# A change to a kernel

A Trainium2 kernel in Tile for eight cores. Each change is traced through the code before it is run; then its result is given, and at the end why.

## The inputs

From the reference program:

~~~python
kernel_name = 'mk_adaln_ffn_d1_seqx_r8_42eab4'
~~~

The reference program's inputs, by name, type and shape, before any split over the cores:

~~~text
x: bfloat16 [64, 32, 512]
cond_128: bfloat16 [64, 128]
L0_cond_W0: bfloat16 [128, 128]
L0_cond_b0: bfloat16 [128]
L0_cond_W1: bfloat16 [128, 128]
L0_cond_b1: bfloat16 [128]
L0_cond_W2: bfloat16 [128, 8]
L0_cond_b2: bfloat16 [8]
L0_cond_weight: bfloat16 [8, 32, 32, 1]
L0_cond_bias_k: bfloat16 [8, 32]
L0_ffn_gate_w: bfloat16 [512, 8]
L0_ffn_up_w: bfloat16 [512, 1024]
L0_ffn_down_w: bfloat16 [1024, 512]
L0_ffn_fc1_w: bfloat16 [512, 256]
L0_ffn_fc2_w: bfloat16 [256, 512]
L0_ffn_expert_w: bfloat16 [256, 256]
L0_ffn_ln_gamma: bfloat16 [512]
L0_ffn_ln_beta: bfloat16 [512]
~~~

## The kernel

This version passes the check below.

~~~python
import concourse.bass as bass
import concourse.tile as tile
from concourse import mybir
from concourse.libnrt import (
    PhysicalAddress,
    get_dma_mask_from_physical,
    logical_to_physical_core_id,
)
BF = mybir.dt.bfloat16
F32 = mybir.dt.float32
ALU = mybir.AluOpType
ACTF = mybir.ActivationFunctionType
AX = mybir.AxisListType
EPS = 1e-5
ARMS = 256
ALL, LEFT, RIGHT = slice(0, 512), slice(0, 256), slice(256, 512)
ZCOLS = ((slice(0, 384), slice(384, 512)), (slice(0, 256),), (slice(0, 256),))
LANDINGS = (
    (((1, 3), LEFT), ((3, 6), LEFT), ((1, 3), RIGHT), ((3, 6), RIGHT), ((6, 7), ALL), ((7, 8), ALL)),
    (((1, 3), ALL), ((3, 6), ALL), ((6, 8), ALL)),
    (((1, 3), ALL), ((3, 6), ALL), ((6, 8), ALL)),
)
FIRST = [sum(len(n) for n in LANDINGS[:w]) for w in range(4)]
def input_shard_spec() -> dict[str, tuple]:
    eight = ("core_a", "core_b", "hbm")
    return {"x": (eight, None, None), "cond_128": (eight, None)}
def _root(arm):
    lg = arm.logical - arm.logical % 8
    phys = logical_to_physical_core_id(lg, arm.node_id_4, trn_type="TRN2")
    mask = get_dma_mask_from_physical(int(arm) % 128, phys)
    return PhysicalAddress.from_phys(phys), mask
def _arriving(ranks):
    p0 = logical_to_physical_core_id(0, 0, trn_type="TRN2")
    masks = [get_dma_mask_from_physical(logical_to_physical_core_id(k, 0, trn_type="TRN2"), p0) for k in ranks]
    return sum(bin(m).count("1") for m in masks)
def kernel(tc: tile.TileContext, ins: dict, outs: list) -> None:
    nc = tc.nc
    with (
        tc.tile_pool(name="w", bufs=1) as wp,
        tc.tile_pool(name="s", bufs=1) as sp,
        tc.tile_pool(name="ps_a", bufs=1, space=bass.MemoryType.PSUM) as ps_a,
        tc.tile_pool(name="ps_1", bufs=1, space=bass.MemoryType.PSUM) as ps_1,
        tc.tile_pool(name="ps_u", bufs=4, space=bass.MemoryType.PSUM) as ps_u,
        tc.tile_pool(name="ps_z", bufs=2, space=bass.MemoryType.PSUM) as ps_z,
        nc.allow_non_contiguous_dma(reason="small transposed loads"),
        nc.allow_low_precision("bf16 operands of matmuls"),
        tc.manual_schedule(),
    ):
        _body(tc, nc, ins, outs[0], wp, sp, ps_a, ps_1, ps_u, ps_z)
def _body(tc, nc, ins, out, wp, sp, ps_a, ps_1, ps_u, ps_z):
    x, cond = ins["x"], ins["cond_128"]
    POOL, SP = mybir.EngineType.Pool, mybir.EngineType.SP
    pe, act, dve, pool, sync = nc.tensor, nc.scalar, nc.vector, nc.gpsimd, nc.sync
    recv = [wp.tile([128, 8, 512], BF, name=f"recv{t}") for t in range(2)]
    outsb = [wp.tile([128, n], BF, name=f"outsb{n}_{w}") for w, n in enumerate((512, 256, 256))]
    condT = sp.tile([128, 8], BF, name="condT")
    w0 = sp.tile([128, 128], BF, name="w0")
    w1 = sp.tile([128, 128], BF, name="w1")
    w2 = sp.tile([128, 8], BF, name="w2")
    b0 = sp.tile([128, 1], BF, name="b0")
    b1 = sp.tile([128, 1], BF, name="b1")
    b2 = sp.tile([1, 8], BF, name="b2")
    wk = sp.tile([128, 2, 32], BF, name="wk")
    bk = sp.tile([8, 32], BF, name="bk")
    gw = sp.tile([128, 4, 8], BF, name="gw")
    x_sb = wp.tile([128, 2, 512], BF, name="x_sb")
    fc1 = wp.tile([128, 4, 256], BF, name="fc1")
    ew = wp.tile([128, 2, 256], BF, name="ew")
    fc2 = wp.tile([128, 2, 512], BF, name="fc2")
    up = [wp.tile([128, 4, 256], BF, name=f"up{i}") for i in range(4)]
    dn = [wp.tile([128, 4, 512], BF, name=f"dn{i}") for i in range(2)]
    gam = wp.tile([128, 512], BF, name="gam")
    bet = wp.tile([128, 512], BF, name="bet")
    gam2 = wp.tile([128, 256], BF, name="gam2")
    bet2 = wp.tile([128, 256], BF, name="bet2")
    xs = wp.tile([128, 2, 256], BF, name="xs")
    ident = sp.tile([128, 128], BF, name="ident")
    warm = sp.tile([128, 256], BF, name="warm")
    ones = sp.tile([128, 128], BF, name="ones")
    epst = sp.tile([128, 1], F32, name="epst")
    act.preload_act_table_set("gelu_and_others")
    dve.memset(warm[:], 0.0)
    dve.memset(ident[:], 1.0)
    dve.memset(ones[:], 1.0)
    dve.memset(epst[:], EPS)
    upv = ins["L0_ffn_up_w"][:, :].rearrange("(j p) m -> p j m", p=128)
    dnv = ins["L0_ffn_down_w"][:, :].rearrange("(i j p) m -> i p j m", p=128, i=2)
    for dst, src in (
        (condT[:], cond[:, :].rearrange("b d -> d b")),
        (w0[:], ins["L0_cond_W0"][:, :]),
        (w1[:], ins["L0_cond_W1"][:, :]),
        (wk[:], ins["L0_cond_weight"][:, :, :, :].rearrange("(c k) o i u -> (k o) c (i u)", c=2)),
        (w2[:], ins["L0_cond_W2"][:, :]),
        (ew[:], ins["L0_ffn_expert_w"][:, :].rearrange("(j p) m -> p j m", p=128)),
        (x_sb[:], x[:, :, :].rearrange("(g b) i h -> (b i) g h", g=2)),
        (fc2[:], ins["L0_ffn_fc2_w"][:, :].rearrange("(j p) m -> p j m", p=128)),
        (up[0][:], upv[:, :, 0:256]),
        (up[1][:], upv[:, :, 256:512]),
        (up[2][:], upv[:, :, 512:768]),
        (up[3][:], upv[:, :, 768:1024]),
        (fc1[:], ins["L0_ffn_fc1_w"][:, :].rearrange("(j p) m -> p j m", p=128)),
        (dn[0][:], dnv[0]),
        (dn[1][:], dnv[1]),
        (bet[:], ins["L0_ffn_ln_beta"][:].partition_broadcast(128)),
        (gam[:], ins["L0_ffn_ln_gamma"][:].partition_broadcast(128)),
        (bet2[:], ins["L0_ffn_ln_beta"][:].rearrange("(s h) -> s h", s=2).unsqueeze(1).to_broadcast([2, 64, 256])),
        (gam2[:], ins["L0_ffn_ln_gamma"][:].rearrange("(s h) -> s h", s=2).unsqueeze(1).to_broadcast([2, 64, 256])),
    ):
        sync.dma_start(out=dst, in_=src)
    pool.dma_start(out=b0[:], in_=ins["L0_cond_b0"][:].rearrange("(p o) -> p o", o=1))
    pool.dma_start(out=b1[:], in_=ins["L0_cond_b1"][:].rearrange("(p o) -> p o", o=1))
    pool.dma_start(out=b2[:], in_=ins["L0_cond_b2"][:].rearrange("(o k) -> o k", o=1))
    pool.dma_start(out=bk[:], in_=ins["L0_cond_bias_k"][:, :])
    pool.affine_select(out=ident[:], in_=ident[:], pattern=[[-1, 128]], compare_op=ALU.is_equal,
                       fill=0.0, base=0, channel_multiplier=1)
    pool.dma_start(out=gw[:], in_=ins["L0_ffn_gate_w"][:, :].rearrange("(j p) e -> p j e", p=128))
    for v in range(2):
        for s in range(2):
            pool.tensor_copy(out=xs[64 * s:64 * s + 64, v, :],
                             in_=x_sb[64 * v:64 * v + 64, 1, 256 * s:256 * s + 256])
    wz = ps_z.tile([128, 512], F32, name="z")
    def dummy(n, count=1):
        for _ in range(count):
            pe.matmul(wz[:, :n], lhsT=warm[:, :128], rhs=warm[:, :n], start=True, stop=True)
    dummy(256, 10)
    h1p = ps_a.tile([128, 8], F32, name="a")
    pe.matmul(h1p[:], lhsT=w0[:], rhs=condT[:], start=True, stop=True)
    h1 = sp.tile([128, 8], BF, name="h1")
    act.activation(out=h1[:], in_=h1p[:], func=ACTF.Gelu, bias=b0[:, 0:1])
    dummy(256, 2)
    h2p = ps_a.tile([128, 8], F32, name="a")
    pe.matmul(h2p[:], lhsT=w1[:], rhs=h1[:], start=True, stop=True)
    h2s = sp.tile([128, 8], BF, name="h2s")
    act.activation(out=h2s[:], in_=h2p[:], func=ACTF.Gelu, bias=b1[:, 0:1])
    act.preload_act_table_set("natural_log_exp_and_others")
    h2 = sp.tile([128, 8, 32], BF, name="h2")
    wkr = sp.tile([128, 2, 4, 32], BF, name="wkr")
    dve.tensor_copy(out=wkr[:], in_=wk[:].unsqueeze(2).to_broadcast([128, 2, 4, 32]))
    dve.tensor_copy(out=h2[:], in_=h2s[:].unsqueeze(2).to_broadcast([128, 8, 32]))
    dummy(256, 2)
    lg = ps_a.tile([128, 2, 8], F32, name="a")
    for g in range(2):
        pe.matmul(lg[:, g, :], lhsT=ones[0:1, :], rhs=b2[:], start=g == 0, stop=False, skip_group_check=True)
    wtp = ps_u.tile([128, 8, 32], F32, name="u")
    for c in range(2):
        pe.matmul(wtp[:, 4 * c:4 * c + 4, :].rearrange("p k o -> p (k o)"),
                  lhsT=wkr[:, c].rearrange("p b i -> p (b i)"), rhs=ident[:],
                  start=True, stop=True, skip_group_check=True)
    for g in range(2):
        pe.matmul(lg[:, g, :], lhsT=h2[:, 4 * g:4 * g + 4, :].rearrange("p b i -> p (b i)"), rhs=w2[:],
                  start=False, stop=True, skip_group_check=True)
    etp = ps_z.tile([128, 2, 256], F32, name="z")
    for mj in range(2):
        for lj in range(2):
            pe.matmul(etp[:, mj, lj * 128:(lj + 1) * 128], lhsT=ew[:, lj, mj * 128:(mj + 1) * 128],
                      rhs=ident[:], start=True, stop=True, skip_group_check=True)
    dummy(256, 3)
    mx = sp.tile([128, 2], F32, name="mx")
    dve.tensor_reduce(out=mx[:], in_=lg[:], axis=AX.X, op=ALU.max)
    ls = sp.tile([128, 2, 8], F32, name="ls")
    dve.tensor_tensor(out=ls[:], in0=lg[:], in1=mx[:].unsqueeze(2).to_broadcast([128, 2, 8]), op=ALU.subtract)
    wt = sp.tile([128, 32, 8], BF, name="wt")
    dve.tensor_copy(out=wt[:].rearrange("p o k -> p k o"), in_=wtp[:])
    es = sp.tile([128, 2, 8], BF, name="es")
    act.activation(out=es[:], in_=ls[:], func=ACTF.Exp)
    et = sp.tile([128, 2, 256], BF, name="et")
    act.copy(out=et[:, 0, :], in_=etp[:, 0, :])
    pr = sp.tile([128, 2, 32, 8], BF, name="pr")
    sm = sp.tile([128, 2], F32, name="smx")
    rs = sp.tile([128, 2], F32, name="rs")
    red = sp.tile([128, 2, 32], F32, name="red")
    ag = sp.tile([128, 2, 32], BF, name="ag")
    def mix(g):
        dve.tensor_tensor(out=pr[:, g], in0=wt[:], in1=es[:, g, :].unsqueeze(1).to_broadcast([128, 32, 8]), op=ALU.mult)
    def reduce(g):
        dve.tensor_reduce(out=red[:, g], in_=pr[:, g], axis=AX.X, op=ALU.add)
    def scale(g):
        dve.tensor_scalar(out=ag[:, g], in0=red[:, g], scalar1=rs[:, g:g + 1], scalar2=None, op0=ALU.mult)
    mix(0)
    dve.tensor_reduce(out=sm[:], in_=es[:], axis=AX.X, op=ALU.add)
    reduce(0)
    dve.reciprocal(out=rs[:], in_=sm[:])
    scale(0)
    mix(1)
    esp = ps_a.tile([8, 256], F32, name="a")
    for g in range(2):
        pe.matmul(esp[:, g * 128:(g + 1) * 128], lhsT=es[:, g, :], rhs=ident[:], start=True, stop=True,
                  skip_group_check=True)
    esT = [sp.tile([8, 128], BF, name=f"esT{g}") for g in range(2)]
    for g in range(2):
        act.copy(out=esT[g][:], in_=esp[:, g * 128:(g + 1) * 128])
    abp = [ps.tile([128, 32], F32, name=n) for ps, n in ((ps_1, "u"), (ps_a, "a"))]
    agb = [sp.tile([128, 32], BF, name=f"agb{g}") for g in range(2)]
    def bias(g):
        pe.matmul(abp[g][:], lhsT=esT[g][:], rhs=bk[:], start=True, stop=True)
        act.activation(out=agb[g][:], in_=abp[g][:], func=ACTF.Copy, scale=rs[:, g:g + 1])
    bias(0)
    act.copy(out=et[:, 1, :], in_=etp[:, 1, :])
    xcT = wp.tile([128, 4, 2, 4, 32], BF, name="xcT")
    xps = [ps_u.tile([128, 2, 4, 32], F32, name="u") for _ in range(4)]
    def conv(g):
        for j in range(4):
            for b in range(4):
                pe.matmul(xps[b][:, g, j, :], lhsT=x_sb[32 * b:32 * b + 32, g, j * 128:(j + 1) * 128],
                          rhs=ag[32 * b:32 * b + 32, g, :], start=g == 0 and j == 0, stop=False, skip_group_check=True)
        for j in range(4):
            for b in range(4):
                pe.matmul(xps[b][:, g, j, :], lhsT=ones[32 * b:32 * b + 1, :], rhs=agb[g][32 * b:32 * b + 1, :],
                          start=False, stop=True, skip_group_check=True)
        for b in range(4):
            if b < 2:
                act.copy(out=xcT[:, :, g, b, :], in_=xps[b][:, g])
            else:
                dve.tensor_copy(out=xcT[:, :, g, b, :], in_=xps[b][:, g])
    mps = [ps_z.tile([128, 512], F32, name="z") for _ in range(2)]
    mm = wp.tile([128, 2, 512], BF, name="mm")
    def fold(lj, mj):
        pe.matmul(mps[lj][:], lhsT=et[:, mj, lj * 128:(lj + 1) * 128], rhs=fc2[:, mj, :], start=mj == 0, stop=mj == 1)
    fold(0, 0)
    bias(1)
    conv(0)
    reduce(1)
    scale(1)
    fold(1, 0)
    fold(0, 1)
    fold(1, 1)
    for lj in range(2):
        act.copy(out=mm[:, lj, :], in_=mps[lj][:])
    xc2 = xcT[:].rearrange("p j g b o -> p j (g b o)")
    def xc(j, t):
        return xc2[:, j, t * 128:(t + 1) * 128]
    r2 = wp.tile([128, 2, 8, 128], BF, name="r2")
    def up_matmul(u, t, h, cs):
        for c in cs:
            for j in range(4):
                pe.matmul(u[:, c, :], lhsT=up[2 * h + c // 2][:, j, (c % 2) * 128:(c % 2 + 1) * 128], rhs=xc(j, t),
                          start=j == 0, stop=j == 3, skip_group_check=True)
    def up_half(t, h, ps=ps_u, middle=None):
        u = ps.tile([128, 4, 128], F32, name="z" if ps is ps_z else "u")
        up_matmul(u, t, h, (0, 1, 2))
        if middle:
            middle()
        up_matmul(u, t, h, (3,))
        r1 = up_relu(u, t, h)
        dve.tensor_tensor(out=r2[:, t, 4 * h:4 * h + 4, :], in0=r1[:], in1=r1[:], op=ALU.mult)
    def up_relu(u, t, h):
        r1 = sp.tile([128, 4, 128], BF, name=f"r1_{t}{h}")
        act.activation(out=r1[:], in_=u[:], func=ACTF.Relu)
        return r1
    up_half(0, 0, ps_1, lambda: conv(1))
    up_half(0, 1, ps_z)
    gp = ps_a.tile([128, 2, 8], F32, name="a")
    for t in range(2):
        for j in range(4):
            pe.matmul(gp[:, t, :], lhsT=xc(j, t), rhs=gw[:, j, :], start=j == 0, stop=j == 3, skip_group_check=True)
    gs = sp.tile([128, 2, 8], F32, name="gs")
    act.copy(out=gs[:], in_=gp[:])
    top = sp.tile([128, 2, 8], F32, name="top")
    rw = sp.tile([128, 2], F32, name="rw")
    rwr = sp.tile([128, 2, 128], BF, name="rwr")
    for t in range(2):
        dve.max(out=top[:, t, :], in_=gs[:, t, :])
    dve.tensor_tensor(out=rw[:], in0=top[:, :, 0], in1=top[:, :, 1], op=ALU.add)
    dve.tensor_copy(out=rwr[:], in_=rw[:].unsqueeze(2).to_broadcast([128, 2, 128]))
    up_half(1, 0)
    xl = wp.tile([128, 2, 256], BF, name="xl")
    xlp = ps_u.tile([128, 2, 256], F32, name="u")
    for l in range(2):
        for j in range(4):
            pe.matmul(xlp[:, l, :], lhsT=fc1[:, j, l * 128:(l + 1) * 128], rhs=xc2[:, j, :],
                      start=j == 0, stop=j == 3, skip_group_check=True)
    xb = [wp.tile([128, n], F32, name=f"xb{w}") for w, n in enumerate((512, 256, 256))]
    pool.tensor_tensor(out=xb[0][:], in0=x_sb[:, 0, :], in1=bet[:], op=ALU.add)
    for v in range(2):
        pool.tensor_tensor(out=xb[1 + v][:], in0=xs[:, v, :], in1=bet2[:], op=ALU.add)
    ov = out[:, :, :].rearrange("b i h -> (b i) h").rearrange("(r t p) h -> t p r h", t=2, p=128)
    gm = (gam, gam2, gam2)
    halves = [1, 2, 2]
    st = [sp.tile([128, halves[w], len(ZCOLS[w]), 6], F32, name=f"st{w}") for w in range(3)]
    mv = [sp.tile([128, 2], F32, name=f"mv{w}") for w in range(3)]
    lv = [sp.tile([128, 1], F32, name=f"lv{w}") for w in range(3)]
    rstd = [sp.tile([128, 1], F32, name=f"rstd{w}") for w in range(3)]
    tt = [wp.tile([128, n], F32, name=f"tt{w}") for w, n in enumerate((512, 256, 256))]
    zs = [[ps.tile([128, c.stop - c.start], F32, name=n) for c in cols]
          for cols, ps, n in zip(ZCOLS[:1], (ps_z,), "z")]
    def parts(toks):
        return ([(xl[:, l, toks], mm[:, l, :]) for l in range(2)],
                [(r2[:, toks.start // 128, c, toks.start % 128:(toks.stop - 1) % 128 + 1], dn[c // 4][:, c % 4, :])
                 for c in range(8)])
    def down(w, i, ab, first, last):
        c = ZCOLS[w][i]
        n = 128 // halves[w]
        for k, (a, b) in enumerate(ab):
            for s in range(halves[w]):
                pe.matmul(zs[w][i][n * s:n * s + n, :], lhsT=a, rhs=b[:, 256 * s + c.start:256 * s + c.stop],
                          start=first and k == 0, stop=last and k == len(ab) - 1, skip_group_check=True)
    def stats(w, i):
        dve.bn_stats(out=st[w][:, 0, i], in_=zs[w][i][:])
    def spread(w):
        act.copy(out=st[w][0:64, 1], in_=st[w][64:128, 0])
        (dve.tensor_copy if w == 2 else act.copy)(out=st[w][64:128, 1], in_=st[w][0:64, 0])
    def moments(w):
        dve.bn_aggr(out=mv[w][:], in_=st[w][:].rearrange("p a b s -> p (a b) s"))
        act.activation(out=lv[w][:], in_=mv[w][:, 1:2], func=ACTF.Ln, bias=epst[:])
    def inverse(w):
        act.activation(out=rstd[w][:], in_=lv[w][:], func=ACTF.Exp, scale=-0.5)
    def centre(w):
        for z, c in zip(zs[w], ZCOLS[w]):
            dve.scalar_tensor_tensor(out=tt[w][:, c], in0=z[:], scalar=mv[w][:, 0:1], in1=gm[w][:, c],
                                     op0=ALU.subtract, op1=ALU.mult)
    def finish(w, c):
        dve.scalar_tensor_tensor(out=outsb[w][:, c], in0=tt[w][:, c], scalar=rstd[w][:], in1=xb[w][:, c],
                                 op0=ALU.mult, op1=ALU.add)
    with tc.collective(replica_groups=[list(range(8))], shared_outs=[recv[0][:], recv[1][:]], sems=FIRST[3]) as cc_:
        def exchange(*waves):
            for arm in tc.SwitchCoreId([POOL, SP], n=ARMS):
                r = arm.logical % 8
                if r == 0 and 0 in waves:
                    cc_.wait_entry_barrier(synchronizes=[recv[0][:], recv[1][:]])
                for w in waves:
                    sems = cc_.sems[FIRST[w]:]
                    rows = slice(64 * (w - 1), 64 * w) if w else slice(0, 128)
                    into = recv[w > 0]
                    if r == 0:
                        if w == 0:
                            sync.dma_start(out=ov[0, :, 0, :], in_=outsb[0][:])
                        else:
                            pool.dma_start(out=ov[1, rows, 0, :].rearrange("q (s h) -> s q h", s=2), in_=outsb[w][:])
                        for sem, ((lo, hi), c) in zip(sems, LANDINGS[w]):
                            cc_.wait_inc(sem, halves[w] * _arriving(range(lo, hi)),
                                         acquire=[into[rows, k, c] for k in range(lo, hi)])
                            queue = pool if w and lo == 3 else sync
                            queue.dma_start(out=ov[w > 0, rows, lo:hi, c], in_=into[rows, lo:hi, c])
                        continue
                    pa, m = _root(arm)
                    for sem, ((lo, hi), c) in zip(sems, LANDINGS[w]):
                        if lo <= r < hi:
                            for s in range(halves[w]):
                                to, of = (into[rows, r, c], outsb[w][:, c]) if w == 0 else (
                                    into[rows, r, 256 * s:256 * s + 256], outsb[w][64 * s:64 * s + 64, :])
                                cc_.remote_dma(to, of, remote_sem=sem, pid=pa.pnc, routing_id=pa.rid,
                                               dma_engine_mask=m)
        rbp = ps_a.tile([128, 256], F32, name="a")
        for k in range(2):
            pe.matmul(rbp[:, k * 128:(k + 1) * 128], lhsT=rwr[:, k, :], rhs=ident[:], start=True, stop=True,
                      skip_group_check=True)
        rb = sp.tile([128, 256], F32, name="rb")
        act.copy(out=rb[:], in_=rbp[:])
        dve.tensor_tensor(out=xl[:], in0=xlp[:], in1=rb[:].unsqueeze(1).to_broadcast([128, 2, 256]), op=ALU.mult)
        lin, ffn = parts(slice(0, 128))
        down(0, 0, ffn[:4], True, False)
        down(0, 1, ffn[:4], True, False)
        down(0, 0, ffn[4:] + lin, False, True)
        stats(0, 0)
        down(0, 1, ffn[4:] + lin, False, True)
        stats(0, 1)
        u11 = [ps_u.tile([128, 4, 64], F32, name="u") for _ in range(2)]
        r11 = [sp.tile([128, 4, 64], BF, name=f"r1_11{v}") for v in range(2)]
        def up_last(v):
            n = (128, 64)[v]
            for c in range(4):
                for j in range(4):
                    for k in range(0, 128, n):
                        pe.matmul(u11[v][k:k + n, c, :],
                                  lhsT=up[2 + c // 2][:, j, c % 2 * 128 + k:c % 2 * 128 + k + n],
                                  rhs=xc(j, 1)[:, 64 * v:64 * v + 64], start=j == 0, stop=j == 3, skip_group_check=True)
        def relu(v):
            act.activation(out=r11[v][:], in_=u11[v][:], func=ACTF.Relu)
        def square(v):
            o = r2[:, 1, 4:8, 64 * v:64 * v + 64]
            if v == 0:
                act.activation(out=o, in_=r11[v][:], func=ACTF.Square)
            else:
                dve.tensor_tensor(out=o, in0=r11[v][:], in1=r11[v][:], op=ALU.mult)
        def project(w):
            zs.append([ps_u.tile([128, 256], F32, name="u")])
            lin, ffn = parts(slice(64 + 64 * w, 128 + 64 * w))
            down(w, 0, lin + ffn, True, True)
        up_last(0)
        relu(0)
        moments(0)
        square(0)
        inverse(0)
        centre(0)
        finish(0, LEFT)
        project(1)
        up_last(1)
        stats(1, 0)
        finish(0, RIGHT)
        exchange(0)
        spread(1)
        relu(1)
        moments(1)
        inverse(1)
        square(1)
        centre(1)
        finish(1, slice(0, 256))
        project(2)
        stats(2, 0)
        spread(2)
        moments(2)
        inverse(2)
        centre(2)
        finish(2, slice(0, 256))
        exchange(1, 2)
~~~

## The check

Each version is built for the chip and then run in the instruction-level simulator with its race detector on. The run must end, and the outputs must be finite and agree with the reference within bounds. A version can fail by a data race, a semaphore race, a deadlock, NaN or inf, wrong values, a read of memory that it has not written, or a refusal by the build. The simulator fills memory that was never written with NaN and refuses most reads of bytes that still belong to an earlier tile. Tile gives a tile its slot at its first write; tiles of one tag take their slots in the order in which the code first writes them, while other ready work may be reordered; a deadlock over slots is found when the kernel is built.

## Change 1, to the kernel above

~~~diff
--- before.py
+++ after.py
@@ -16,7 +16,7 @@
 ALL, LEFT, RIGHT = slice(0, 512), slice(0, 256), slice(256, 512)
 ZCOLS = ((slice(0, 384), slice(384, 512)), (slice(0, 256),), (slice(0, 256),))
 LANDINGS = (
-    (((1, 3), LEFT), ((3, 6), LEFT), ((1, 3), RIGHT), ((3, 6), RIGHT), ((6, 7), ALL), ((7, 8), ALL)),
+    (((1, 3), LEFT), ((3, 6), LEFT), ((1, 6), RIGHT), ((6, 8), ALL)),
     (((1, 3), ALL), ((3, 6), ALL), ((6, 8), ALL)),
     (((1, 3), ALL), ((3, 6), ALL), ((6, 8), ALL)),
 )
@@ -356,9 +356,9 @@
         stats(0, 1)
         u11 = [ps_u.tile([128, 4, 64], F32, name="u") for _ in range(2)]
         r11 = [sp.tile([128, 4, 64], BF, name=f"r1_11{v}") for v in range(2)]
-        def up_last(v):
+        def up_last(v, cs=range(4)):
             n = (128, 64)[v]
-            for c in range(4):
+            for c in cs:
                 for j in range(4):
                     for k in range(0, 128, n):
                         pe.matmul(u11[v][k:k + n, c, :],
@@ -372,30 +372,33 @@
                 act.activation(out=o, in_=r11[v][:], func=ACTF.Square)
             else:
                 dve.tensor_tensor(out=o, in0=r11[v][:], in1=r11[v][:], op=ALU.mult)
-        def project(w):
-            zs.append([ps_u.tile([128, 256], F32, name="u")])
-            lin, ffn = parts(slice(64 + 64 * w, 128 + 64 * w))
-            down(w, 0, lin + ffn, True, True)
+        lin1, ffn1 = parts(slice(128, 192))
+        lin2, ffn2 = parts(slice(192, 256))
+        zs += [[ps_u.tile([128, 256], F32, name="u")] for _ in range(2)]
         up_last(0)
         relu(0)
         moments(0)
         square(0)
         inverse(0)
+        down(1, 0, lin1 + ffn1[:4], True, False)
+        up_last(1, range(2))
+        down(1, 0, ffn1[4:], False, True)
+        up_last(1, range(2, 4))
         centre(0)
         finish(0, LEFT)
-        project(1)
-        up_last(1)
+        right = sp.tile([128, 256], F32, name="right")
+        act.mul(out=right[:], in_=tt[0][:, RIGHT], mul=rstd[0][:])
+        pool.tensor_tensor(out=outsb[0][:, RIGHT], in0=right[:], in1=xb[0][:, RIGHT], op=ALU.add)
+        exchange(0)
         stats(1, 0)
-        finish(0, RIGHT)
-        exchange(0)
+        relu(1)
+        square(1)
+        down(2, 0, lin2 + ffn2, True, True)
         spread(1)
-        relu(1)
         moments(1)
         inverse(1)
-        square(1)
         centre(1)
         finish(1, slice(0, 256))
-        project(2)
         stats(2, 0)
         spread(2)
         moments(2)
~~~

### Trace

1. The diff, hunk by hunk.
 - `LANDINGS[0]` goes from six entries to four. The two RIGHT groups become `((1, 6), RIGHT)`, and ranks 6 and 7 share `((6, 8), ALL)`. This touches `FIRST`, the `sems=` count, and the waits and stores of wave 0.
 - `up_last(v, cs=range(4))` takes a range of chunks; it touches `u11[v]`.
 - `project` is removed. `lin1/ffn1`, `lin2/ffn2` and two `zs` tiles of tag "u" in `ps_u` are named earlier.
 - `down(1, ...)` is split in two, with the first half of `up_last(1)` between them. `down(2, ...)` moves ahead of `spread(1)`.
 - `finish(0, RIGHT)` on the Vector engine becomes `act.mul` into a new tile `right` plus `pool.tensor_tensor` into `outsb[0][:, RIGHT]`. `exchange(0)` moves up, and `relu(1)` and `square(1)` come earlier.

2. Semaphore numbering. `FIRST` becomes [0, 4, 7, 10], and `sems=FIRST[3]` asks for 10. Wave 0 uses sems 0 to 3, wave 1 uses 4 to 6, wave 2 uses 7 to 9. `zip(sems, LANDINGS[w])` stops at the landing count, so wave 0 never reaches sem 4. The ranges are disjoint.

3. Wave 0 run by rank. Ranks 1 and 2 match entry 0 (LEFT, sem 0) and entry 2 (RIGHT, sem 2). Ranks 3, 4 and 5 match entry 1 (sem 1) and entry 2. Ranks 6 and 7 match only entry 3 (sem 3). Can the root's wait on sem 2 be met by part of the senders? It waits for `halves[0] * _arriving(range(1, 6))`, which is 1 times the sum of the mask bits of all five senders, and each sends to sem 2 once. Only the full set reaches that total. Sem 3 likewise needs both 6 and 7. No other wave touches these semaphores, so neither wait has a second way to be met.

4. Coverage of the output. `ov[0, rows, 1:3, LEFT]`, `3:6 LEFT`, `1:6 RIGHT`, `6:8 ALL` and the root's own column 0 tile all eight ranks once. The `acquire` list names `into[rows, k, c]` for exactly the k and c that the following store reads. The largest store has 128 × 5 runs, far below the 65,535 descriptors per engine in the Trainium skill's DMA page.

5. Slots of tag "u" in `ps_u`, four deep, by first write: `wtp`, `xps[0..3]`, the tile of `up_half(1, 0)`, `xlp`, `u11[0]`, `zs[1]`, `u11[1]`, `zs[2]`. Naming both `zs` tiles early takes no slot. `zs[1]` follows one of the `xps` tiles, last read by the copies in `conv(1)`. `u11[1]` follows the `up_half(1, 0)` tile, last read by its Relu. `zs[2]` follows `xlp`, last read by the multiply into `xl`. All those readers precede in the code and need nothing later, so no slot cycle arises. The order is also what the old `project(1)`, `up_last(1)`, `project(2)` gave.

6. Does interrupting the accumulation in `zs[1]` lose its partial sum? The first piece has k = 0 with `start` for s = 0 (partitions 0 to 63) and s = 1 (64 to 127), over 2 + 4 operand pairs. The interleaved `up_last(1, range(2))` raises `start` at j = 0, but in `u11[1]`, another PSUM tile and so another bank. A start clears bits only in its own 2 KiB bank and quadrants. The second piece passes `first=False`, so it adds, and its last pair carries `stop`. All ten pairs enter once: lin 2, ffn 4, ffn 4.

7. The split inside `u11[1]`. For c = 0, every j from 0 to 3 runs for k = 0 and k = 64 before c = 1 begins. The k halves occupy separate quadrants. Chunks 2 and 3 come in the second call, after 0 and 1 are complete, so a start for c = 2 clears bits of finished columns only and leaves their data. `relu(1)` stands after both calls and reads whole chunks.

8. Operands on the tensor queue. `parts(slice(128, 192))` gives r2 index 1, columns 0 to 64; `slice(192, 256)` gives 64 to 128. `ffn1[:4]` reads chunks 0 to 3, written in `up_half(1, 0)`; `ffn1[4:]` reads chunks 4 to 7, columns 0 to 64, written by `square(0)`, already issued above. `ffn2` reads columns 64 to 128, written by `square(1)`, now placed before `down(2, ...)`. Every producer is written before its read, so Tile sees each dependency.

9. Circular waits across engines? The tensor queue: `up_last(0)`, down 1 first part, `up_last(1)` chunks 0 and 1, down 1 second part (needs `square(0)`), chunks 2 and 3, down 2 (needs `square(1)`). The Scalar queue: `relu(0)`, Ln, `square(0)`, Exp, `act.mul`, `relu(1)`, copies of `spread(1)`. `act.mul` needs `centre(0)`, which needs `moments(0)` and wave 0 sums only. The Vector queue: aggregate 0, centre 0, LEFT, `stats(1, 0)`, `square(1)`, aggregate 1. `stats(1, 0)` needs down 1, which needs only `square(0)`. `square(1)` needs `relu(1)`, which needs chunks 2 and 3. Every edge points backwards in the written order, so nothing closes.

10. The new arithmetic. `right` is [128, 256] fp32, 1 KiB per partition, written by `act.mul` before the Pool add reads it. It equals `tt * rstd`, and the add of `xb[0]` gives what the old fused operation gave. Is a per-partition multiplier legal there? The ScalarE page allows a scale that is an immediate or a [128,1] pointer operand, and `rstd[0][:]` is [128, 1] fp32. It is written by `inverse(0)`. RIGHT, 256 to 512, spans both pieces of `centre(0)`, 0 to 384 and 384 to 512, both earlier.

11. The Pool add has SBUF operands only: `right`, `xb[0]`, `outsb[0]`. Pool's ban on PSUM is not met. `xb[0]` was written by Pool itself over the same partitions and long before; Tile tracks the edge.

12. The moved `exchange(0)`. Senders read `outsb[0]` LEFT (Vector) and RIGHT (Pool), the root reads all of it. Could a transfer issued from Pool overtake the Pool add, given that consecutive Pool instructions are no barrier between cores? The add precedes the switch in the code, and its write to `outsb[0][:, RIGHT]` is a tracked access that the transfer reads, so Tile emits the semaphore. On the root, SP may stall in wave 0 waits, but no SP or Pool work other than `exchange(1, 2)` follows. Senders' wave 0 needs nothing from the root's later work.

13. Reads of `zs[1]`: `stats(1, 0)` and `centre(1)` follow the closing down call. `spread(1)` still follows `stats(1, 0)`, and `stats(2, 0)` follows down 2.

14. Weighing. No fault was found. The riskiest new access is the send of `outsb[0][:, RIGHT]`, now produced by Pool; it is closed by `pool.tensor_tensor(out=outsb[0][:, RIGHT], ...)` standing before `exchange(0)`. A smaller doubt is the builder's acceptance of an AP in `act.mul`, which the engine's scale operand supports. The forecast is that the version passes.

Verdict before the run: it passes the check (chance of passing: 87 in 100).

### Result

The version passed the check.

## Why change 1 passed

A near version read memory that it had not written, or went out of bounds:

~~~text
concourse.bass_interp.WorkerFailure: Worker process crashed during simulation: 1 (exit code 1), 2 (exit code 1), 3 (exit code 1), 4 (exit code 1), 5 (exit code 1), 6 (exit code 1), 7 (exit code 1), 8 (exit code 1)
Worker 1 raised RuntimeError: Attempt to read data for sbuf tensor r2_315 (id: 60) accessed memory that's uninitialized
(The other workers' errors are in this exception's `raised`, and on stderr.)
~~~

From that version to this one:

~~~diff
--- before.py
+++ after.py
@@ -385,5 +385,4 @@
         down(1, 0, ffn1[4:], False, True)
         up_last(1, range(2, 4))
-        down(2, 0, lin2 + ffn2, True, True)
         centre(0)
         finish(0, LEFT)
@@ -395,4 +394,5 @@
         relu(1)
         square(1)
+        down(2, 0, lin2 + ffn2, True, True)
         spread(1)
         moments(1)
~~~

The place where this change breaks most easily is the second token half of `r2`. `down(2, 0, lin2 + ffn2, True, True)` multiplies by `r2[:, 1, c, 64:128]` for c = 0 to 7. Chunks 0 to 3 come from `up_half(1, 0)`. Chunks 4 to 7 of those columns have one writer, `square(1)`, which needs `relu(1)`, which needs all of `up_last(1)`.

Here the code reads `relu(1)`, `square(1)`, then `down(2, ...)`. Tile makes a read wait for writers that the code places before it, so the sums wait for the Vector multiply in `square(1)`.

The near version placed the same `down(2, ...)` directly after `up_last(1, range(2, 4))`, ahead of `relu(1)` and `square(1)`. No earlier write of those bytes existed to wait for. Its run stopped with a read of `r2_315` that was "uninitialized" on worker 1, with all eight workers listed as crashed. The message names the tensor but not the instruction; the readers are the matmuls of the moved line, since that move is the whole difference and every other read of `r2` stands where it stands in the version that passed.

The deciding rule comes from the code order and Tile's dependency tracking: the writer must be written before its reader. For the other token half, `square(0)` likewise precedes `down(1, 0, ffn1[4:], False, True)`.

On a chip. No chip run of this version is shown, and a pass in the simulator leaves that open.

The trace in hindsight. The forecast was right. Step 8 decided it: "`ffn2` reads columns 64 to 128, written by `square(1)`, now placed before `down(2, ...)`", which is the order the near version lacks. Step 14 ranked the Pool write of `outsb[0][:, RIGHT]` as the riskiest access instead, although the near failure lies in `r2`. The result settles the doubt about `act.mul` with `rstd[0][:]`: the build accepted it and the values agreed.

To carry over. When a matmul group is moved earlier among activations and squares, list for each operand slice, here `r2[:, 1, 4:8, 64:128]`, its only writer and check that the code places that writer before the read.
